# Four-layer graph convolution with softmax aggregation over edges sorted by destination

A Trainium2 kernel in raw Bass, and a series of changes to it. Each change is traced through the code, then its result is given.

An encoder loop over seven groups of seven node tiles normalises `h`, applies ReLU, transposes and multiplies by the encoder weights, and stores the result with an edge bias into the DRAM table. In each of four layers, chunks of 26 edges per partition gather table rows, and scans on the vector engine carry a running maximum, denominator and numerator whose rows are stored into `state`. A merge step then joins the partial sums across partitions, and indirect gathers fetch each node's final row from `state` into `ends`. The node stage runs a two-matmul MLP with normalisations over the seven groups and writes the table for the next layer. Every engine runs its own instruction stream, and hand-written semaphores order all accesses between them.

## The inputs

The reference program's inputs, by name, type and shape:

~~~text
x: float32 [6250, 64]
src: int32 [206250]
dst: int32 [206250]
edge_attr_64: float32 [206250, 64]
L0_gnn_enc_node_w: float32 [64, 64]
L0_gnn_enc_node_b: float32 [64]
L0_gnn_enc_edge_w: float32 [64, 64]
L0_gnn_enc_edge_b: float32 [64]
L0_gnn_ln_g: float32 [4, 64]
L0_gnn_ln_b: float32 [4, 64]
L0_gnn_mlp1_w: float32 [4, 64, 128]
L0_gnn_mlp1_b: float32 [4, 128]
L0_gnn_mlp_ln_g: float32 [4, 128]
L0_gnn_mlp_ln_b: float32 [4, 128]
L0_gnn_mlp2_w: float32 [4, 128, 64]
L0_gnn_mlp2_b: float32 [4, 64]
L0_gnn_t: float32 [4]
~~~

## The kernel

This version passes the check below. Parts that the changes do not touch are left out, as marked.

~~~python
import concourse.bass as bass
from concourse import mybir
from contextlib import ExitStack
N_NODES = 6250
N_EDGES = 206250
C = 64
C2 = 2 * C
LAYERS = 4
P = 128
COLS = -(-N_EDGES // P)
F = 26
CHUNKS = COLS // F
PAIRS = CHUNKS // 2
assert CHUNKS * F == COLS and CHUNKS % 2 == 0
FX = F + 1
EDGE_ROWS = P * COLS
TILES = -(-N_NODES // P)
GROUP = 7
GROUPS = TILES // GROUP
assert GROUPS * GROUP == TILES
EMPTY_ROW = EDGE_ROWS
SPARE_ROW = EDGE_ROWS + 1
STATE_ROWS = EDGE_ROWS + 1 + P
HALF_A = 16
HALF_B = F - HALF_A
OH = F // 2
EPS_MSG = 1e-7
EPS_DEN = 1e-16
EPS_LN = 1e-5
BIG = 1e38
BANK = 512
def build_program(nc, x, src, dst, attr, enc_w, edge_w, edge_bias, w1, w2, b2, rows, consts, out):
    f32, bf16, i32 = mybir.dt.float32, mybir.dt.bfloat16, mybir.dt.int32
    ALU = mybir.AluOpType
    ACT = mybir.ActivationFunctionType
    AX = mybir.AxisListType
    ds = bass.ds
    table = nc.dram_tensor("node_table", (TILES * P, C), f32, kind="Internal").ap()
    state = nc.dram_tensor("edge_state", (STATE_ROWS, 3 * C), f32, kind="Internal").ap()
    table_v = table.rearrange("(t p) c -> p t c", p=P)
    state_v = state[0:EDGE_ROWS, :].rearrange("(p k f) c -> k p (f c)", p=P, k=CHUNKS)
    ctx = ExitStack()
    with ctx:
        def sb(name, shape, dt=f32):
            return ctx.enter_context(nc.sbuf_tensor(name, shape, dt))
        def sem(name):
            return ctx.enter_context(nc.semaphore(name))
# ... lines 48 to 52 left out
        edgew_s = sb("edgew_s", [P, P])
        edgeb_s = sb("edgeb_s", [P, C])
        w1_s = sb("w1_s", [C + 1, C2])
        w2_s = sb("w2_s", [C2, C + 2])
        b2_s = sb("b2_s", [1, C])
        rows_s = sb("rows_s", [P, 2 * C + 1])
        gamma_row, beta_row, t_col = rows_s[:, 0:C], rows_s[:, C:2 * C], rows_s[:, 2 * C:2 * C + 1]
        eps_ln = sb("eps_ln", [P, 1])
        t_eps = sb("t_eps", [P, 1])
        dst_f = sb("dst_f", [P, COLS + 1])
        dst_i = sb("dst_i", [P, COLS + 1], i32)
        start_neg = dst_i[:, 0:COLS].bitcast(f32)
        lo_bf = sb("lo_bf", [P, COLS], bf16)
        hi_bf = sb("hi_bf", [P, COLS], bf16)
        hist = sb("hist", [P, TILES])
        hist_tmp = sb("hist_tmp", [P, 3, TILES])
        end_i = sb("end_i", [P, TILES], i32)
        flags = sb("flags", [P, 8])
        first_end_i = sb("first_end_i", [P, 1], i32)
# ... lines 72 to 76 left out
        relu_s = [sb(f"relu_s{s}", [P, C, F]) for s in range(2)]
        arena = sb("arena", [P, TILES * 3 * C])
        def arena_tile(i):
            return arena[:, i * C * FX:(i + 1) * C * FX]
# ... lines 81 to 87 left out
        def cf(flat):
            return flat.rearrange("p (c f) -> p c f", c=C)
# ... lines 90 to 119 left out
        psum = ctx.enter_context(nc.psum_tensor("psum", [P, 8 * BANK], f32))
# ... lines 121 to 169 left out
        chain_exps = sem("chain_exps")
        chained = sem("chained")
        chained_ps = sem("chained_ps")
        first_end_in = sem("first_end_in")
        join_steps = sem("join_steps")
        merge_args = sem("merge_args")
        merge_exps = sem("merge_exps")
        merged_ready = sem("merged_ready")
        merged_stored = sem("merged_stored")
        ends_part = [sem(f"ends_part{s}") for s in range(2)]
        ends_in = sem("ends_in")
        node_steps_a = sem("node_steps_a")
        pre_ready = sem("pre_ready")
        preT_done = sem("preT_done")
        preT_copied = sem("preT_copied")
        hid_done = sem("hid_done")
        stats_done = sem("stats_done")
        var_ready = sem("var_ready")
        dev_ready = sem("dev_ready")
# ... lines 189 to 191 left out
        normT_ready = sem("normT_ready")
        conv_done = sem("conv_done")
        h_added = sem("h_added")
        stats2_done = sem("stats2_done")
        var2_ready = sem("var2_ready")
        dev2_ready = sem("dev2_ready")
        rstd2_done = sem("rstd2_done")
        zt_steps = sem("zt_steps")
        zt_ready = sem("zt_ready")
        z_ready = sem("z_ready")
        tab_ready = sem("tab_ready")
        table_out = sem("table_out")
        enc = {k: sem("enc_" + k) for k in ("stats", "var", "dev", "rstd", "norm", "relu", "T", "Tcopy", "mm", "z", "tab")}
        pe_passed = sem("pe_passed")
        pool_passed = sem("pool_passed")
        dve_passed = sem("dve_passed")
        x_again = sem("x_again")
        out_ready = sem("out_ready")
        out_stored = sem("out_stored")
        block = ctx.enter_context(nc.Block())
        def wait(eng, s, count):
            if not (isinstance(count, int) and count <= 0):
                eng.wait_ge(s, count)
        def hold(eng, passed, s, count):
            if not (isinstance(count, int) and count <= 0):
                eng.wait_ge(s, count)
                eng.sem_inc(passed, 1)
        def chunk_pairs(eng, layer, body):
            peel = 1 if isinstance(layer, int) else 0
            if peel:
                for s in range(2):
                    body(layer * CHUNKS + s, s, s, False)
            with eng.Fori(peel, PAIRS - 1) as j:
                for s in range(2):
                    body(layer * CHUNKS + 2 * j + s, 2 * j + s, s, False)
            for s in range(2):
                k = CHUNKS - 2 + s
                body(layer * CHUNKS + k, k, s, s == 1)
        def idx_count(layer, k, s):
            if isinstance(k, int):
                return (layer * PAIRS + (k - s) // 2 + 1) * 16
            return (layer * CHUNKS + k - s + 2) * 8
        def group_steps(eng, body):
            body(0, True, True, False)
            with eng.Fori(1, GROUPS - 1) as i:
                body(i, True, True, True)
            body(GROUPS - 1, False, True, True)
            body(GROUPS, False, False, True)
        def all_layers(eng, body):
            body(0)
            with eng.Fori(1, LAYERS) as layer:
                body(layer)
        @block.sync
        def _(sp):
            sp.dma_start(h[:, :], x).then_inc(x_in, 16)
            sp.dma_start(cst[:, :], consts).then_inc(const_in, 16)
            sp.dma_start(encw_s[:, :], enc_w).then_inc(const_in, 16)
            sp.dma_start(edgew_s[:, :], edge_w).then_inc(const_in, 16)
            sp.dma_start(edgeb_s[:, :], edge_bias).then_inc(const_in, 16)
            sp.dma_start(dst_i[:, :], dst).then_inc(dst_in, 16)
            def load_params(layer):
                sp.dma_start(w1_s[:, :], w1[layer]).then_inc(params_in, 16)
                sp.dma_start(w2_s[:, :], w2[layer]).then_inc(params_in, 16)
                sp.dma_start(b2_s[:, :], b2[layer]).then_inc(params_in, 16)
                sp.dma_start(rows_s[:, :], rows[layer]).then_inc(params_in, 16)
            def load_chunk(k, s):
                sp.dma_start(idx_s[s][:, :], src[k]).then_inc(idx_in[s], 16)
                sp.dma_start(attr_s[s][:, :], attr[k]).then_inc(attr_in[s], 16)
            load_params(0)
            for s in range(2):
                load_chunk(s, s)
            sp.wait_ge(made, 1)
            sp.dma_start(state[EMPTY_ROW:EMPTY_ROW + 1, :], merged[0:1, :]).then_inc(empty_out, 16)
            sp.dma_start(state[SPARE_ROW:STATE_ROWS, :], merged[:, :]).then_inc(empty_out, 16)
            with sp.Fori(0, GROUPS) as g:
                sp.wait_ge(enc["tab"], g + 1)
                sp.dma_start(table_v[:, ds(g * GROUP, GROUP), :],
                             tab[:, :].rearrange("p (t c) -> p t c", c=C)).then_inc(table_out, 16)
            def layer_body(layer):
                def chunk(n, k, s, last):
                    wait(sp, summed, n + 1)
                    if not (isinstance(k, int) and k >= CHUNKS - 2):
                        load_chunk(k + 2, s)
                    else:
                        load_chunk(k + 2 - CHUNKS, s)
                    sp.wait_ge(rows_ready, n + 1)
                    sp.dma_start(state_v[k], rows_out[:, :]).then_inc(rows_stored, 16)
                chunk_pairs(sp, layer, chunk)
                with sp.Fori(0, GROUPS) as g:
                    sp.wait_ge(tab_ready, layer * GROUPS + g + 1)
                    sp.dma_start(table_v[:, ds(g * GROUP, GROUP), :],
                                 tab[:, :].rearrange("p (t c) -> p t c", c=C)).then_inc(table_out, 16)
            layer_body(0)
            with sp.Fori(1, LAYERS) as layer:
                load_params(layer)
                layer_body(layer)
            sp.dma_start(rows_out[:, 0:TILES * C], x).then_inc(x_again, 16)
            for s in range(2):
                sp.wait_ge(idx_in[s], 16 * (LAYERS * PAIRS + 1))
                sp.wait_ge(attr_in[s], 16 * (LAYERS * PAIRS + 1))
            sp.wait_ge(out_ready, 1)
            sp.dma_start(out, z[:, :]).then_inc(out_stored, 16)
            sp.wait_ge(out_stored, 16)
            sp.wait_ge(table_out, 16 * GROUPS * (LAYERS + 1))
            sp.wait_ge(rows_stored, 16 * CHUNKS * LAYERS)
            sp.wait_ge(merged_stored, 16 * LAYERS)
            sp.wait_ge(empty_out, 32)
        @block.gpsimd
        def _(pool):
            def layer_body(layer):
                hold(pool, pool_passed, table_out, 16 * GROUPS * (layer + 1))
                def chunk(n, k, s, last):
                    wait(pool, summed, n - 1)
                    hold(pool, pool_passed, idx_in[s], idx_count(layer, k, s))
                    for f in range(F):
                        part = gathered_a if f < HALF_A else gathered_b
                        pool.indirect_dma_start(
                            gathered[s][:, C * f:C * f + C], None, table,
                            bass.IndirectOffsetOnAxis(ap=idx_s[s][:, f:f + 1], axis=0)).then_inc(part[s], 16)
                chunk_pairs(pool, layer, chunk)
                hold(pool, pool_passed, rows_stored, 16 * CHUNKS * (layer + 1))
                if isinstance(layer, int):
                    hold(pool, pool_passed, flags_ready, 1)
                    hold(pool, pool_passed, empty_out, 32)
                pool.indirect_dma_start(first_end[:, :], None, state,
                                        bass.IndirectOffsetOnAxis(ap=first_end_i[:, 0:1], axis=0)).then_inc(first_end_in, 16)
                hold(pool, pool_passed, merged_ready, layer + 1)
                pool.indirect_dma_start(state, bass.IndirectOffsetOnAxis(ap=merge_to_i[:, 0:1], axis=0),
                                        merged[:, :], None).then_inc(merged_stored, 16)
                if isinstance(layer, int):
                    pool.wait_ge(end_ready, 1)
                hold(pool, pool_passed, merged_stored, 16 * (layer + 1))
                def ends_landed(g):
                    per_layer = (GROUPS + 1 - g % 2) // 2
                    hold(pool, ends_in, ends_part[g % 2], 16 * GROUP * (layer * per_layer + g // 2 + 1))
                for g in range(GROUPS):
                    for tile in range(g * GROUP, (g + 1) * GROUP):
                        pool.indirect_dma_start(
                            ends[:, tile, :], None, state,
                            bass.IndirectOffsetOnAxis(ap=end_i[:, tile:tile + 1], axis=0)).then_inc(ends_part[g % 2], 16)
                    if g >= 1:
                        ends_landed(g - 1)
                ends_landed(GROUPS - 1)
            all_layers(pool, layer_body)
        @block.tensor
        def _(pe):
            pe.wait_ge(const_in, 64)
            with pe.Fori(0, GROUPS) as g:
                hold(pe, pe_passed, enc["relu"], g + 1)
                for i in range(GROUP):
                    last = pe.transpose(preT_ps[0:C, P * i:P * i + P], pre[:, C * i:C * i + C], ident)
                last.then_inc(enc["T"], 1)
                pe.wait_ge(enc["Tcopy"], g + 1)
                for i in range(GROUP):
                    last = pe.matmul(conv_ps[:, C * i:C * i + C], preT[:, P * i:P * i + P], encw_s[:, :],
                                     start=True, stop=True)
                last.then_inc(enc["mm"], 1)
            def histogram(n, s):
                pe.wait_ge(relu_done, n + 1)
                for half in range(2):
                    pe.wait_ge(hot_ready, 2 * n + half + 1)
                    for f in range(OH):
                        last = pe.matmul(hist_ps[s], one_hot[:, half, P * f:P * f + P],
                                         one_hot_hi[:, half, TILES * f:TILES * f + TILES],
                                         start=(half == 0 and f == 0), stop=(half == 1 and f == OH - 1),
                                         skip_group_check=True)
                    last.then_inc(hot_used, 1)
            def layer_body(layer):
                def chunk(n, k, s, last_chunk):
                    count = idx_count(layer, k, s)
                    wait(pe, relu_done, n - 1)
                    if isinstance(layer, int):
                        wait(pe, hist_done, n - 1)
                    pe.wait_ge(attr_in[s], count)
                    for bank in range(0, F * C, BANK):
# ... lines 367 to 381 left out
                if isinstance(layer, int):
                    histogram(CHUNKS - 1, 1)
                    pe.wait_ge(hist_done, CHUNKS)
                    pe.matmul(small_ps[:, 0:TILES], upper, hist[:, :], start=True, stop=True)
                    pe.matmul(small_ps[:, TILES:2 * TILES], ones, hist[:, :], start=True, stop=True).then_inc(prefix_done, 1)
                    pe.wait_ge(flags_ready, 1)
                    pe.matmul(chain_neg_ps, flags[:, 4:5].to_broadcast([P, C]), ident,
# ... lines 389 to 399 left out
                def turn_pre(n):
                    pe.wait_ge(pre_ready, n + 1)
                    hold(pe, pe_passed, preT_copied, n)
                    for i in range(GROUP):
                        last = pe.transpose(preT_ps[0:C, P * i:P * i + P], pre[:, C * i:C * i + C], ident)
                    last.then_inc(preT_done, 1)
                def hidden(n):
                    pe.wait_ge(preT_copied, n + 1)
                    wait(pe, norm_ready, n)
                    for i in range(GROUP):
                        last = pe.matmul(hid_ps[:, C2 * i:C2 * i + C2], preT[:, P * i:P * i + P], w1_s[:, :],
                                         start=True, stop=True)
                    last.then_inc(hid_done, 1)
                def turn_norm(n):
                    pe.wait_ge(norm_ready, n + 1)
                    hold(pe, pe_passed, normT_ready, n)
                    for i in range(GROUP):
                        last = pe.transpose(normT_ps[:, P * i:P * i + P], norm[:, C2 * i:C2 * i + C2], ident)
                    last.then_inc(normT_done, 1)
                def conv(n):
                    pe.wait_ge(normT_ready, n + 1)
                    wait(pe, h_added, n)
                    for i in range(GROUP):
                        pe.matmul(conv_ps[:, C * i:C * i + C], normT[:, P * i:P * i + P], w2_s[:, 0:C],
                                  start=True, stop=False)
                        last = pe.matmul(conv_ps[:, C * i:C * i + C], ones[0:1, :], b2_s[:, :],
                                         start=False, stop=True)
                    last.then_inc(conv_done, 1)
                pe.wait_ge(params_in, 64 * (layer + 1))
                turn_pre(layer * GROUPS)
                hidden(layer * GROUPS)
                def step(i, has_next, has_this, has_previous):
                    n = layer * GROUPS + i
                    if has_this:
                        turn_norm(n)
                    if has_next:
                        turn_pre(n + 1)
                    if has_this:
                        conv(n)
                    if has_next:
                        hidden(n + 1)
                group_steps(pe, step)
            all_layers(pe, layer_body)
        @block.scalar
        def _(act):
            act.wait_ge(made, 1)
            with act.Fori(0, GROUPS) as g:
                act.wait_ge(enc["var"], g + 1)
                act.activation(dev[:, :], moments[:, :].rearrange("p (t m) -> p t m", m=2)[:, :, 1], ACT.Sqrt,
                               bias=eps_ln[:, :]).then_inc(enc["dev"], 1)
                act.wait_ge(enc["norm"], g + 1)
                wait(act, enc["T"], g)
                act.activation(pre[:, :], zt[:, :], ACT.Relu).then_inc(enc["relu"], 1)
                act.wait_ge(enc["T"], g + 1)
                act.activation(preT[0:C, :], preT_ps[0:C, :], ACT.Copy).then_inc(enc["Tcopy"], 1)
            def layer_body(layer):
                act.wait_ge(params_in, 64 * (layer + 1))
                act.activation(t_eps[:, :], t_col, ACT.Copy, scale=EPS_MSG).then_inc(teps_ready, 1)
                act.wait_ge(teps_ready, layer + 1)
                act.wait_ge(idle_ready, layer + 1)
                def front(n, k, s):
                    act.wait_ge(summed, n + 1)
                    wait(act, weighted, n - 1)
                    act.activation(relu_s[s][:, :, :], sums[s].rearrange("p (f c) -> p c f", c=C),
                                   ACT.Relu).then_inc(relu_done, 1)
                    act.activation(cf(starts_x)[:, :, 1:FX],
                                   start_neg[:, ds(k * F, F)].unsqueeze(1).to_broadcast([P, C, F]), ACT.Copy)
                    act.wait_ge(relu_done, n + 1)
                    act.activation(cf(logit)[:, :, 1:FX], relu_s[s][:, :, :], ACT.Identity,
                                   bias=t_eps[:, :], scale=t_col).then_inc(logit_done, 1)
                def chunk(n, k, s, last):
                    act.wait_ge(exps_in, n + 1)
                    act.activation(cf(decay)[:, :, 1:FX], cf(decay)[:, :, 1:FX], ACT.Exp)
                    act.activation(cf(weight)[:, :, 1:FX], cf(weight)[:, :, 1:FX], ACT.Exp).then_inc(exps_out, 1)
                    wait(act, rows_stored, 16 * n)
                    by_row = rows_out[:, :].rearrange("p (f w) -> p f w", f=F)
                    act.activation(by_row[:, :, 0:C], cf(run_max)[:, :, 1:FX].rearrange("p c f -> p f c"),
# ... lines 477 to 498 left out
                def copy_pre(n):
                    act.wait_ge(preT_done, n + 1)
                    wait(act, hid_done, n)
                    act.activation(preT[0:C, :], preT_ps[0:C, :], ACT.Copy).then_inc(preT_copied, 1)
                copy_pre(layer * GROUPS)
                def step(i, has_next, has_this, has_previous):
                    n = layer * GROUPS + i
                    if has_this:
                        act.wait_ge(var_ready, n + 1)
                        act.activation(dev[:, :], moments[:, :].rearrange("p (t m) -> p t m", m=2)[:, :, 1], ACT.Sqrt,
                                       bias=eps_ln[:, :]).then_inc(dev_ready, 1)
                    if has_previous:
# ... lines 511 to 513 left out
                    if has_this:
                        act.wait_ge(normT_done, n + 1)
                        wait(act, conv_done, n)
                        act.activation(normT, normT_ps, ACT.Relu, bias=w2_s[:, C + 1:C + 2],
                                       scale=w2_s[:, C:C + 1]).then_inc(normT_ready, 1)
                    if has_next:
                        copy_pre(n + 1)
                    if has_previous:
                        act.wait_ge(zt_ready, n)
                        act.activation(z[:, ds((i - 1) * GROUP * C, GROUP * C)], zt[:, :], ACT.Relu).then_inc(z_ready, 1)
                group_steps(act, step)
            all_layers(act, layer_body)
        @block.vector
        def _(v):
            v.memset(eps_ln[:, :], EPS_LN)
            v.memset(preT[C:C + 1, :], 1.0)
            v.memset(merged[:, :], 0.0).then_inc(set_up, 1)
            v.wait_ge(set_up, 1)
            v.memset(merged[:, C:2 * C], 1.0).then_inc(made, 1)
            v.wait_ge(x_in, 16)
            v.wait_ge(const_in, 64)
            with v.Fori(0, GROUPS) as g:
                for i in range(GROUP):
                    last = v.bn_stats(stats[:, 6 * i:6 * i + 6], h[:, ds(g * GROUP * C + i * C, C)])
                last.then_inc(enc["stats"], 1)
                hold(v, dve_passed, enc["stats"], g + 1)
                for i in range(GROUP):
                    last = v.bn_aggr(moments[:, 2 * i:2 * i + 2], stats[:, 6 * i:6 * i + 6])
                last.then_inc(enc["var"], 1)
                v.wait_ge(enc["dev"], g + 1)
                v.reciprocal(rstd[:, :], dev[:, :]).then_inc(enc["rstd"], 1)
                v.wait_ge(enc["rstd"], g + 1)
                for i in range(GROUP):
                    last = v.tensor_scalar(zt[:, C * i:C * i + C], h[:, ds(g * GROUP * C + i * C, C)],
                                           moments[:, 2 * i:2 * i + 1], rstd[:, i:i + 1], ALU.subtract, ALU.mult)
                last.then_inc(enc["norm"], 1)
                v.wait_ge(enc["mm"], g + 1)
                v.wait_ge(table_out, g * 16)
                v.tensor_copy(z[:, ds(g * GROUP * C, GROUP * C)], conv_ps).then_inc(enc["z"], 1)
                v.tensor_tensor(tab[:, :].rearrange("p (t c) -> p t c", c=C),
                                conv_ps.rearrange("p (t c) -> p t c", c=C),
                                edgeb_s[:, :].unsqueeze(1).to_broadcast([P, GROUP, C]), ALU.add).then_inc(enc["tab"], 1)
            v.wait_ge(enc["z"], GROUPS)
            v.memset(h[:, :], 0.0)
            v.memset(cf(run_max)[:, :, F:FX], 0.0)
            v.memset(cf(run_den[1])[:, :, F:FX], 0.0)
            v.memset(cf(run_num[1])[:, :, F:FX], 0.0)
            v.memset(hist[:, :], 0.0)
            v.memset(chain_max[:, 0:1], 0.0)
            v.memset(chain_den[:, 0:1], 0.0)
            v.memset(chain_num[:, 0:1], 0.0)
            v.tensor_copy(iota_bf[:, :], iota)
# ... lines 566 to 568 left out
            digits2 = run_num[0][:, 0:COLS].bitcast(i32)
            v.tensor_scalar(digits, dst_i[:, 1:COLS + 1], P - 1, None, ALU.bitwise_and)
            v.tensor_scalar(digits2, dst_i[:, 1:COLS + 1], 7, None, ALU.logical_shift_right).then_inc(set_up, 1)
            v.wait_ge(set_up, 2)
            v.tensor_copy(lo_bf[:, :], digits)
# ... lines 574 to 576 left out
            v.wait_ge(set_up, 3)
            v.tensor_scalar(start_neg, start_neg, -BIG, None, ALU.mult).then_inc(set_up, 1)
            v.tensor_scalar(run_den[0][:, 0:COLS], dst_f[:, 1:COLS + 1], dst_f[:, 1:2], 0.0, ALU.is_equal, ALU.add,
                            accum_out=flags[:, 0:1]).then_inc(set_up, 1)
# ... lines 581 to 594 left out
            def hot_ones(n, k):
                for half in range(2):
                    wait(v, hot_used, 2 * n + half - 1)
                    cols = ds(k * F + half * OH, OH)
                    v.tensor_tensor(one_hot[:, half, :].rearrange("p (f m) -> p f m", f=OH),
                                    iota_bf[:, :].unsqueeze(1).to_broadcast([P, OH, P]),
                                    lo_bf[:, cols].unsqueeze(2).to_broadcast([P, OH, P]), ALU.is_equal)
                    v.tensor_tensor(one_hot_hi[:, half, :].rearrange("p (f m) -> p f m", f=OH),
                                    iota_bf[:, 0:TILES].unsqueeze(1).to_broadcast([P, OH, TILES]),
                                    hi_bf[:, cols].unsqueeze(2).to_broadcast([P, OH, TILES]),
                                    ALU.is_equal).then_inc(hot_ready, 1)
            def take_counts(n, s):
                v.wait_ge(hot_used, 2 * n + 2)
                v.tensor_tensor(hist[:, :], hist_ps[s], hist[:, :], ALU.add).then_inc(hist_done, 1)
            def layer_body(layer):
# ... lines 610 to 612 left out
                def chunk(n, k, s, last):
                    v.tensor_copy(cf(logit)[:, :, 0:1], cf(run_max)[:, :, F:FX]).then_inc(carried, 1)
                    v.wait_ge(logit_done, n + 1)
                    v.wait_ge(carried, n + 1)
                    wait(v, max_copied, n)
                    v.tensor_tensor_scan(run_max[:, :], starts_x, logit, 0.0, ALU.add, ALU.max).then_inc(scanned, 1)
                    v.wait_ge(scanned, n + 1)
# ... lines 620 to 630 left out
                    v.scalar_tensor_tensor(cf(wmsg)[:, :, 1:FX], relu_s[s][:, :, :], EPS_MSG, cf(weight)[:, :, 1:FX],
                                           ALU.add, ALU.mult).then_inc(weighted, 1)
                    wait(v, rows_ready, n - 1)
                    v.wait_ge(weighted, n + 1)
                    v.tensor_tensor_scan(run_den[s][:, :], decay, weight, 0.0, ALU.mult, ALU.add)
# ... lines 636 to 643 left out
                if isinstance(layer, int):
                    take_counts(CHUNKS - 1, 1)
                    v.wait_ge(prefix_done, 1)
                    v.tensor_copy(hist_tmp[:, 0, :], small_ps[:, TILES:2 * TILES]).then_inc(end_steps, 1)
                    v.wait_ge(end_steps, 1)
                    v.tensor_tensor_scan(hist_tmp[:, 1, :], ones[:, 0:TILES], hist_tmp[:, 0, :], 0.0, ALU.mult,
                                         ALU.add).then_inc(end_steps, 1)
                    v.wait_ge(end_steps, 2)
                    v.tensor_tensor(hist_tmp[:, 1, :], hist_tmp[:, 1, :], hist_tmp[:, 0, :], ALU.subtract).then_inc(end_steps, 1)
                    v.wait_ge(end_steps, 3)
                    v.tensor_tensor(hist_tmp[:, 1, :], small_ps[:, 0:TILES], hist_tmp[:, 1, :], ALU.add).then_inc(end_steps, 1)
                    v.tensor_scalar(hist_tmp[:, 0, :], hist[:, :], 0.0, None, ALU.is_gt).then_inc(end_steps, 1)
                    v.wait_ge(end_steps, 5)
                    v.scalar_tensor_tensor(hist_tmp[:, 2, :], hist_tmp[:, 1, :], -1.0 - EMPTY_ROW, hist_tmp[:, 0, :],
                                           ALU.add, ALU.mult).then_inc(end_steps, 1)
                    v.wait_ge(end_steps, 6)
                    v.tensor_scalar(end_i[:, :], hist_tmp[:, 2, :], float(EMPTY_ROW), None, ALU.add).then_inc(end_ready, 1)
                    v.wait_ge(chain_neg_ready, 1)
                    v.wait_ge(empty_out, 32)
                steps = 3 * layer
                v.wait_ge(tail_copied, layer + 1)
                v.tensor_tensor_scan(chain_max[:, 1:P + 1], chain_neg[:, :], tailT[:, 0:P], 0.0, ALU.add,
                                     ALU.max).then_inc(merge_steps, 1)
                v.wait_ge(merge_steps, steps + 1)
                v.tensor_tensor(chain_a[:, :], chain_max[:, 0:P], chain_max[:, 1:P + 1], ALU.subtract).then_inc(merge_steps, 1)
                v.tensor_tensor(chain_b[:, :], tailT[:, 0:P], chain_max[:, 1:P + 1], ALU.subtract)
                v.wait_ge(merge_steps, steps + 2)
                v.tensor_tensor(chain_a[:, :], chain_a[:, :], chain_neg[:, :], ALU.add).then_inc(chain_args, 1)
# ... lines 672 to 684 left out
                v.wait_ge(merge_exps, layer + 1)
                for j in (1, 2):
                    v.tensor_tensor(merged[:, C * j:C * j + C], first_end[:, C * j:C * j + C], scale_f[:, :], ALU.mult)
                    last = v.tensor_tensor(merge_tmp[:, C * (j - 1):C * j], conv_ps[:, C * j:C * j + C], scale_c[:, :], ALU.mult)
                last.then_inc(join_steps, 2)
                v.wait_ge(join_steps, 3 * layer + 3)
                v.tensor_tensor(merged[:, C:3 * C], merged[:, C:3 * C], merge_tmp[:, :], ALU.add).then_inc(merged_ready, 1)
                def aggregate(i):
                    n = layer * GROUPS + i
                    v.wait_ge(ends_in, n + 1)
                    part = arena[:, ds(i * GROUP * 3 * C, GROUP * 3 * C)].rearrange("p (t w) -> p t w", w=3 * C)
                    q = quot[:, :].rearrange("p (t c) -> p t c", c=C)
                    v.tensor_scalar(q, part[:, :, C:2 * C], EPS_DEN, None, ALU.add).then_inc(node_steps_a, 1)
                    v.wait_ge(node_steps_a, 3 * n + 1)
                    v.reciprocal(quot[:, :], quot[:, :]).then_inc(node_steps_a, 1)
                    v.wait_ge(node_steps_a, 3 * n + 2)
                    v.tensor_tensor(q, part[:, :, 2 * C:3 * C], q, ALU.mult).then_inc(node_steps_a, 1)
                    v.wait_ge(node_steps_a, 3 * n + 3)
                    wait(v, preT_done, n)
                    v.tensor_tensor(pre[:, :], z[:, ds(i * GROUP * C, GROUP * C)], quot[:, :], ALU.add).then_inc(pre_ready, 1)
                aggregate(0)
                def step(i, has_next, has_this, has_previous):
                    n = layer * GROUPS + i
                    if has_this:
                        hold(v, dve_passed, hid_done, n + 1)
                        for j in range(GROUP):
                            last = v.bn_stats(stats[:, 6 * j:6 * j + 6], hid_ps[:, C2 * j:C2 * j + C2])
                        last.then_inc(stats_done, 1)
                        hold(v, dve_passed, stats_done, n + 1)
                        for j in range(GROUP):
                            last = v.bn_aggr(moments[:, 2 * j:2 * j + 2], stats[:, 6 * j:6 * j + 6])
                        last.then_inc(var_ready, 1)
                    if has_previous:
# ... lines 718 to 723 left out
                        last.then_inc(stats2_done, 1)
                        hold(v, dve_passed, stats2_done, n)
                        for j in range(GROUP):
                            last = v.bn_aggr(moments2[:, 2 * j:2 * j + 2], stats2[:, 6 * j:6 * j + 6])
                        last.then_inc(var2_ready, 1)
                    if has_this:
                        v.wait_ge(dev_ready, n + 1)
                        v.reciprocal(rstd[:, :], dev[:, :]).then_inc(rstd_done, 1)
                        v.wait_ge(rstd_done, n + 1)
                        wait(v, normT_done, n)
                        for j in range(GROUP):
                            last = v.tensor_scalar(norm[:, C2 * j:C2 * j + C2], hid_ps[:, C2 * j:C2 * j + C2],
                                                   moments[:, 2 * j:2 * j + 1], rstd[:, j:j + 1], ALU.subtract, ALU.mult)
                        last.then_inc(norm_ready, 1)
                    if has_next:
                        aggregate(i + 1)
                    if has_previous:
                        v.wait_ge(dev2_ready, n)
                        v.reciprocal(rstd2[:, :], dev2[:, :]).then_inc(rstd2_done, 1)
                        v.wait_ge(rstd2_done, n)
                        wait(v, z_ready, n - 1)
                        for j in range(GROUP):
                            last = v.tensor_scalar(zt[:, C * j:C * j + C], h[:, ds((i - 1) * GROUP * C + j * C, C)],
                                                   moments2[:, 2 * j:2 * j + 1], rstd2[:, j:j + 1], ALU.subtract, ALU.mult)
                        last.then_inc(zt_steps, 1)
                        v.wait_ge(zt_steps, 2 * n - 1)
                        zg = zt[:, :].rearrange("p (t c) -> p t c", c=C)
                        v.tensor_tensor(zg, zg, gamma_row.unsqueeze(1).to_broadcast([P, GROUP, C]), ALU.mult).then_inc(zt_steps, 1)
                        v.wait_ge(zt_steps, 2 * n)
                        v.tensor_tensor(zg, zg, beta_row.unsqueeze(1).to_broadcast([P, GROUP, C]), ALU.add).then_inc(zt_ready, 1)
                        v.wait_ge(zt_ready, n)
                        v.wait_ge(table_out, (n - 1 + GROUPS) * 16)
                        v.scalar_tensor_tensor(tab[:, :].rearrange("p (t c) -> p t c", c=C), zg, 0.0,
                                               edgeb_s[:, :].unsqueeze(1).to_broadcast([P, GROUP, C]),
                                               ALU.max, ALU.add).then_inc(tab_ready, 1)
                group_steps(v, step)
            all_layers(v, layer_body)
            v.wait_ge(x_again, 16)
            v.wait_ge(z_ready, GROUPS * LAYERS)
            v.tensor_tensor(z[:, :], z[:, :], rows_out[:, 0:TILES * C], ALU.add).then_inc(out_ready, 1)
def kernel(**inputs):
    import numpy as np
    import concourse.bacc as bacc
    from concourse import mybir as _mybir
    from concourse.bass_utils import run_bass_kernel_spmd
    def arr(name):
        return np.asarray(inputs[name])
    pad_nodes, pad_edges = TILES * P - N_NODES, EDGE_ROWS - N_EDGES
    x = np.concatenate([arr("x"), np.zeros((pad_nodes, C), np.float32)])
    src = np.concatenate([arr("src"), np.zeros(pad_edges, np.int32)])
    dst = np.concatenate([np.full(1, -1, np.int32), arr("dst"), np.full(pad_edges, N_NODES, np.int32)])
    attr = np.concatenate([arr("edge_attr_64"), np.zeros((pad_edges, C), np.float32)])
    g = {k[len("L0_gnn_"):]: arr(k) for k in inputs if k.startswith("L0_gnn_")}
    wide = lambda a: np.broadcast_to(a[..., None, :], a.shape[:-1] + (P, a.shape[-1]))
    edge_w = np.zeros((P, P), np.float32)
    edge_w[:C, :C] = g["enc_edge_w"]
    edge_w[C:, C:] = g["enc_edge_w"]
    consts = np.concatenate([
        np.eye(P), np.triu(np.ones((P, P))), np.ones((P, P)), np.tile(np.arange(P), (P, 1)),
        (np.arange(P) * COLS)[:, None], (SPARE_ROW + np.arange(P))[:, None]], axis=1).astype(np.float32)
    following = lambda a: np.roll(a, -1, axis=0)
    data = {
        "x": x.reshape(TILES, P, C).transpose(1, 0, 2).reshape(P, TILES * C),
        "src": src.reshape(P, CHUNKS, F).transpose(1, 0, 2),
        "dst": np.lib.stride_tricks.sliding_window_view(dst, COLS + 1)[::COLS],
        "attr": attr.reshape(P, CHUNKS, F // 2, 2, C).transpose(1, 3, 4, 2, 0).reshape(CHUNKS, 2 * C, F * C),
        "enc_w": np.concatenate([g["enc_node_w"], g["enc_node_b"][None]]),
        "edge_w": edge_w,
        "edge_bias": wide(g["enc_edge_b"]),
        "w1": np.concatenate([g["mlp1_w"], g["mlp1_b"][:, None]], axis=1),
        "w2": np.concatenate([g["mlp2_w"], g["mlp_ln_g"][:, :, None], g["mlp_ln_b"][:, :, None]], axis=2),
        "b2": g["mlp2_b"][:, None],
        "rows": np.concatenate([wide(following(g["ln_g"])), wide(following(g["ln_b"])), wide(g["t"][:, None])], axis=2),
        "consts": consts,
    }
    data = {f"in_{k}": np.ascontiguousarray(a) for k, a in data.items()}
    nc = bacc.Bacc("TRN2", target_bir_lowering=False, num_devices=1)
    args = [nc.dram_tensor(k, a.shape, _mybir.dt.from_np(a.dtype), kind="ExternalInput").ap() for k, a in data.items()]
    out = nc.dram_tensor("out_nodes", (P, TILES * C), _mybir.dt.float32, kind="ExternalOutput").ap()
    build_program(nc, *args, out)
    result = run_bass_kernel_spmd(nc, [data], core_ids=[0]).results[0]["out_nodes"]
    return result.reshape(P, TILES, C).transpose(1, 0, 2).reshape(TILES * P, C)[:N_NODES]
~~~

## The check

Each version is built for the chip and then run in the instruction-level simulator with its race detector on. The run must end, and the outputs must be finite and agree with the reference within bounds. A version can fail by a data race (a PSUM bank conflict among them), a semaphore race, a deadlock, NaN or inf, wrong values, a read of memory that it has not written, or a refusal by the build. The simulator fills memory that was never written with NaN and refuses most reads of bytes that still belong to an earlier tile.

## Change 1, to the kernel above

~~~diff
--- before.py
+++ after.py
@@ -295,7 +295,7 @@
             sp.wait_ge(table_out, 16 * GROUPS * (LAYERS + 1))
             sp.wait_ge(rows_stored, 16 * CHUNKS * LAYERS)
             sp.wait_ge(merged_stored, 16 * LAYERS)
-            sp.wait_ge(empty_out, 32)
+            sp.wait_ge(empty_out, 16)
         @block.gpsimd
         def _(pool):
             def layer_body(layer):
~~~

The sync engine's last wait on `empty_out`, which two stores into `state` each raise by 16, now asks for 16 instead of 32. Two things are to be checked: whether both of those stores are known to have landed before the sync engine finishes, and whether both increments of `empty_out` are ordered before the wait for 16, so that its outcome is unambiguous.

Two stores raise `empty_out`: `sp.dma_start(state[EMPTY_ROW:EMPTY_ROW + 1, :], merged[0:1, :])` and `sp.dma_start(state[SPARE_ROW:STATE_ROWS, :], merged[:, :])`, by 16 each, 32 in all. In the first layer, where `layer` is the integer 0, the vector engine passes `v.wait_ge(empty_out, 32)`, which needs the full count of both. Its `.then_inc(out_ready, 1)` stands on the final add, later in the same in-order stream. The sync engine passes `sp.wait_ge(out_ready, 1)` before it issues the output store and reaches its closing waits. Both stores into `state` have therefore landed before it finishes, whatever the last wait asks for.

A wait for 16 on a semaphore that two stores in flight share could be met by either of them. Here the chain runs from 32 on `empty_out` to the vector engine, to `out_ready`, to the sync engine. Both increments lie before `sp.wait_ge(empty_out, 16)`, the count already stands at 32 when it is reached, and its outcome is unambiguous.

Verdict: it passes the check.

Result: the version passed the check.

## Change 2, to the kernel above

~~~diff
--- before.py
+++ after.py
@@ -176,7 +176,6 @@
         merge_exps = sem("merge_exps")
         merged_ready = sem("merged_ready")
         merged_stored = sem("merged_stored")
-        ends_part = [sem(f"ends_part{s}") for s in range(2)]
         ends_in = sem("ends_in")
         node_steps_a = sem("node_steps_a")
         pre_ready = sem("pre_ready")
@@ -321,17 +320,9 @@
                 if isinstance(layer, int):
                     pool.wait_ge(end_ready, 1)
                 hold(pool, pool_passed, merged_stored, 16 * (layer + 1))
-                def ends_landed(g):
-                    per_layer = (GROUPS + 1 - g % 2) // 2
-                    hold(pool, ends_in, ends_part[g % 2], 16 * GROUP * (layer * per_layer + g // 2 + 1))
-                for g in range(GROUPS):
-                    for tile in range(g * GROUP, (g + 1) * GROUP):
-                        pool.indirect_dma_start(
-                            ends[:, tile, :], None, state,
-                            bass.IndirectOffsetOnAxis(ap=end_i[:, tile:tile + 1], axis=0)).then_inc(ends_part[g % 2], 16)
-                    if g >= 1:
-                        ends_landed(g - 1)
-                ends_landed(GROUPS - 1)
+                for tile in range(TILES):
+                    pool.indirect_dma_start(ends[:, tile, :], None, state,
+                                            bass.IndirectOffsetOnAxis(ap=end_i[:, tile:tile + 1], axis=0)).then_inc(ends_in, 16)
             all_layers(pool, layer_body)
         @block.tensor
         def _(pe):
@@ -691,7 +682,7 @@
                 v.tensor_tensor(merged[:, C:3 * C], merged[:, C:3 * C], merge_tmp[:, :], ALU.add).then_inc(merged_ready, 1)
                 def aggregate(i):
                     n = layer * GROUPS + i
-                    v.wait_ge(ends_in, n + 1)
+                    v.wait_ge(ends_in, (n + 1) * 16 * GROUP)
                     part = arena[:, ds(i * GROUP * 3 * C, GROUP * 3 * C)].rearrange("p (t w) -> p t w", w=3 * C)
                     q = quot[:, :].rearrange("p (t c) -> p t c", c=C)
                     v.tensor_scalar(q, part[:, :, C:2 * C], EPS_DEN, None, ALU.add).then_inc(node_steps_a, 1)
~~~

The gathers into `ends` now all increment `ends_in` directly, replacing the two `ends_part` semaphores and `ends_landed`, and `aggregate` waits for `(n + 1) * 16 * GROUP`. Two things are to be checked: whether that count of `ends_in` implies that every gather of the group being read has landed, and whether the next layer's writes to `state` and `arena` follow all of these gathers.

`GROUPS` and `GROUP` are both 7, so a layer issues 49 gathers into `ends`, each with `.then_inc(ends_in, 16)` and no wait between them. One group is worth 7 × 16 = 112. In the first layer `aggregate(0)` has n = 0, so `v.wait_ge(ends_in, (n + 1) * 16 * GROUP)` asks for 112, while all 49 gathers, worth 784, may be in flight.

The Trainium skill's page "DMA: Bandwidth & Descriptors" says that a transfer's engines finish independently, and that transfers in flight on one semaphore can fill each other's count. Six gathers of the first group give 96 and one of a later group gives 16. The count is then 112 while the first group's seventh gather has not landed. Different sets of gathers can meet the wait, which is a semaphore race, and on a chip `part` could be read stale.

The second place holds. The last group's wait asks for (layer + 1) × 784, the full total, and `tab_ready`, `zt_ready` and `table_out` carry it to the sync, scalar and gpsimd engines before their writes to `state` and `arena` in the next layer.

Verdict: it fails with a semaphore race.

Result: the version failed with a semaphore race.

~~~text
SemaphoreRace: DVE (I-3149) waits for semaphore $154 ends_in >= 112, which can be met by Pool (I-827) (incremented it to 16), Pool (I-830) (incremented it to 32), Pool (I-833) (incremented it to 48), Pool (I-836) (incremented it to 64), Pool (I-839) (incremented it to 80), Pool (I-842) (incremented it to 96), Pool (I-845) (incremented it to 112) and also by Pool (I-869) (incremented it to 240), Pool (I-872) (incremented it to 256), Pool (I-875) (incremented it to 272), Pool (I-878) (incremented it to 288), Pool (I-881) (incremented it to 304), Pool (I-884) (incremented it to 320), Pool (I-887) (incremented it to 336): on hardware the wait may pass after either.
~~~

## Change 3, to the kernel above

~~~diff
--- before.py
+++ after.py
@@ -198,10 +198,10 @@
         rstd2_done = sem("rstd2_done")
         zt_steps = sem("zt_steps")
         zt_ready = sem("zt_ready")
-        z_ready = sem("z_ready")
+        zt_read = sem("zt_read")
         tab_ready = sem("tab_ready")
         table_out = sem("table_out")
-        enc = {k: sem("enc_" + k) for k in ("stats", "var", "dev", "rstd", "norm", "relu", "T", "Tcopy", "mm", "z", "tab")}
+        enc = {k: sem("enc_" + k) for k in ("stats", "var", "dev", "rstd", "norm", "T", "Tcopy", "mm", "z", "tab")}
         pe_passed = sem("pe_passed")
         pool_passed = sem("pool_passed")
         dve_passed = sem("dve_passed")
@@ -337,7 +337,7 @@
         def _(pe):
             pe.wait_ge(const_in, 64)
             with pe.Fori(0, GROUPS) as g:
-                hold(pe, pe_passed, enc["relu"], g + 1)
+                hold(pe, pe_passed, zt_read, g + 1)
                 for i in range(GROUP):
                     last = pe.transpose(preT_ps[0:C, P * i:P * i + P], pre[:, C * i:C * i + C], ident)
                 last.then_inc(enc["T"], 1)
@@ -448,8 +448,7 @@
                 act.activation(dev[:, :], moments[:, :].rearrange("p (t m) -> p t m", m=2)[:, :, 1], ACT.Sqrt,
                                bias=eps_ln[:, :]).then_inc(enc["dev"], 1)
                 act.wait_ge(enc["norm"], g + 1)
-                wait(act, enc["T"], g)
-                act.activation(pre[:, :], zt[:, :], ACT.Relu).then_inc(enc["relu"], 1)
+                act.activation(pre[:, :], zt[:, :], ACT.Relu).then_inc(zt_read, 1)
                 act.wait_ge(enc["T"], g + 1)
                 act.activation(preT[0:C, :], preT_ps[0:C, :], ACT.Copy).then_inc(enc["Tcopy"], 1)
             def layer_body(layer):
@@ -520,7 +519,7 @@
                         copy_pre(n + 1)
                     if has_previous:
                         act.wait_ge(zt_ready, n)
-                        act.activation(z[:, ds((i - 1) * GROUP * C, GROUP * C)], zt[:, :], ACT.Relu).then_inc(z_ready, 1)
+                        act.activation(z[:, ds((i - 1) * GROUP * C, GROUP * C)], zt[:, :], ACT.Relu).then_inc(zt_read, 1)
                 group_steps(act, step)
             all_layers(act, layer_body)
         @block.vector
@@ -532,7 +531,7 @@
             v.memset(merged[:, C:2 * C], 1.0).then_inc(made, 1)
             v.wait_ge(x_in, 16)
             v.wait_ge(const_in, 64)
-            with v.Fori(0, GROUPS) as g:
+            def encode(g):
                 for i in range(GROUP):
                     last = v.bn_stats(stats[:, 6 * i:6 * i + 6], h[:, ds(g * GROUP * C + i * C, C)])
                 last.then_inc(enc["stats"], 1)
@@ -553,6 +552,9 @@
                 v.tensor_tensor(tab[:, :].rearrange("p (t c) -> p t c", c=C),
                                 conv_ps.rearrange("p (t c) -> p t c", c=C),
                                 edgeb_s[:, :].unsqueeze(1).to_broadcast([P, GROUP, C]), ALU.add).then_inc(enc["tab"], 1)
+            encode(0)
+            with v.Fori(1, GROUPS) as g:
+                encode(g)
             v.wait_ge(enc["z"], GROUPS)
             v.memset(h[:, :], 0.0)
             v.memset(cf(run_max)[:, :, F:FX], 0.0)
@@ -741,7 +743,7 @@
                         v.wait_ge(dev2_ready, n)
                         v.reciprocal(rstd2[:, :], dev2[:, :]).then_inc(rstd2_done, 1)
                         v.wait_ge(rstd2_done, n)
-                        wait(v, z_ready, n - 1)
+                        v.wait_ge(zt_read, GROUPS + n - 1)
                         for j in range(GROUP):
                             last = v.tensor_scalar(zt[:, C * j:C * j + C], h[:, ds((i - 1) * GROUP * C + j * C, C)],
                                                    moments2[:, 2 * j:2 * j + 1], rstd2[:, j:j + 1], ALU.subtract, ALU.mult)
@@ -759,7 +761,7 @@
                 group_steps(v, step)
             all_layers(v, layer_body)
             v.wait_ge(x_again, 16)
-            v.wait_ge(z_ready, GROUPS * LAYERS)
+            v.wait_ge(zt_read, GROUPS * (LAYERS + 1))
             v.tensor_tensor(z[:, :], z[:, :], rows_out[:, 0:TILES * C], ALU.add).then_inc(out_ready, 1)
 def kernel(**inputs):
     import numpy as np
~~~

One semaphore, `zt_read`, replaces `enc["relu"]` and `z_ready`, the scalar engine's wait on `enc["T"]` for `g` goes, and the vector encoder's first iteration is peeled as `encode(0)`. Two things are to be checked: whether the `zt_read` counts and remaining waits order each overwrite of `zt` and `pre` after its readers, and whether `v.wait_ge(table_out, g * 16)` is valid in `encode(0)`.

In the encoder the scalar engine raises `zt_read` once per group as it reads `zt`, 7 in all. The vector engine rewrites `zt` only after `v.wait_ge(enc["mm"], g + 1)`, and the tensor engine's matmuls follow `hold(pe, pe_passed, zt_read, g + 1)`. The scalar engine rewrites `pre` after its own `act.wait_ge(enc["T"], g + 1)`, so the removed wait repeated the previous trip's. `aggregate(0)` writes `pre` after `enc["mm"]` reached 7, past the last encoder transposes; later writes follow `wait(v, preT_done, n)`. In the layers the n-th read brings `zt_read` to 7 + n, and the overwrite before it asks for `GROUPS + n - 1`, the preceding read; at n = 1 that is the encoder's last. The closing count is 7 × 5 = 35 = 7 + 28.

In `encode(0)`, `g` is the integer 0, so the `table_out` wait asks for 0, which a semaphore starting at 0 meets at once. No store has read `tab` yet, since the first needs `enc["tab"]` at 1. `v.Fori(1, GROUPS)` adds six trips, seven in all, and each waits for the `g` earlier stores.

Verdict: it passes the check.

Result: the version passed the check.
